# A change to a kernel

A Trainium2 kernel in raw Bass. Each change is traced through the code before it is run; then its result is given, and at the end why.

## The inputs

From the reference program:

~~~python
kernel_name = 'mk_flamingo_gated_d2_seqx_r4_af06a6'
~~~

The reference program's inputs, by name, type and shape:

~~~text
x: float32 [2, 1024, 256]
ctx_2048: float32 [2, 77, 512]
mask_BxS2_if0: int32 [2, 77]
g_xattn: float32 [2]
g_ffn: float32 [2]
L0_xattn_W_in: float32 [256, 256]
L0_xattn_b_in: float32 [256]
L0_xattn_g_res: float32 [256]
L0_xattn_g_init: float32 [512]
L0_ffn_Wr: float32 [256, 8]
L0_ffn_br: float32 [8]
L0_ffn_W1: float32 [8, 256, 1024]
L0_ffn_b1: float32 [8, 1024]
L0_ffn_W2: float32 [8, 1024, 256]
L0_ffn_b2: float32 [8, 256]
L1_xattn_w_qkv: float32 [768, 256]
L1_xattn_w_proj: float32 [256, 256]
L1_xattn_b_proj: float32 [256]
L1_ffn_gate_w: float32 [32, 256]
L1_ffn_w1: float32 [32, 256, 192]
L1_ffn_w3: float32 [32, 256, 192]
L1_ffn_w2: float32 [32, 192, 256]
L1_ffn_e_bias: float32 [32]
~~~

## The kernel

This version passes the check below. Parts that the changes do not touch are left out, as marked.

~~~python
from contextlib import ExitStack, contextmanager
import numpy as np
import concourse.bass as bass
from concourse import mybir
F32 = mybir.dt.float32
BF16 = mybir.dt.bfloat16
F16 = mybir.dt.float16
U32 = mybir.dt.uint32
I32 = mybir.dt.int32
ALU = mybir.AluOpType
ACT = mybir.ActivationFunctionType
AX = mybir.AxisListType
P = 128
B, S, D = 2, 1024, 256
DK = D // P
NTOK = B * S
NTILE = NTOK // P
TPB = S // P
CL, CD = 77, 512
HB = 512
# ... lines 21 to 26 left out
HEADS, HD = 16, D // 16
GH = 4
NGRP = B * HEADS // GH
KEYS = CL + S
MT = 1 + TPB
QB = (0, 0, 1, 1, 0, 2)
KB = (0, 1, 0, 1, 2, 0)
XCH = 4
CNTB, DEPB = 4, 3
QROWS = len(QB) * HD
AROWS = QROWS + 3
# ... lines 38 to 58 left out
YG_AT = XG_AT + XRING * D * 4
# ... lines 60 to 63 left out
class Chain:
    def __init__(self, eng, sem, carrier=None):
        self.eng, self.sem, self.base, self.k, self.it, self.per, self.carrier = eng, sem, 0, 0, None, 0, carrier
# ... lines 67 to 74 left out
    def turns(self, it, per, times):
        self.base, self.k, self.it, self.per = self.base + self.k, 0, it, per
        yield
        assert self.k == per, (self.k, per)
        self.base, self.k, self.it = self.base + per * times, 0, None
# ... lines 80 to 98 left out
def make_env(nc, ctx, a, out):
# ... lines 100 to 107 left out
    e.sem = new_semaphore
# ... lines 109 to 140 left out
    e.ps = ctx.enter_context(nc.psum_tensor("ps", [P, 8, HB], F32))
# ... lines 142 to 145 left out
    e.qp = dram("q_parts", [3, D, NTOK], BF16)
    e.kp = dram("k_parts", [3, D, B, KEYS], BF16)
# ... lines 148 to 189 left out
def prepare(e):
    nc, a, ps = e.nc, e.a, e.ps
    sem = e.sem
# ... lines 193 to 223 left out
    iota_t = e.xg[:].rearrange("p a b -> p (a b)")[0:CL, 0:S]
# ... lines 225 to 236 left out
    with nc.Block() as block:
        @block.sync
        def _(sp):
            def load(dst, src, loaded):
                sp.dma_start(dst, src, allow_slow_non_contiguous=True).then_inc(loaded, 16)
# ... lines 242 to 247 left out
            for c in range(XCH):
                tiles = slice(c * NTILE // XCH, (c + 1) * NTILE // XCH)
# ... lines 250 to 257 left out
        def _(pool):
# ... lines 259 to 265 left out
            g.iota(iota_t, pattern=[[1, S]], base=0, channel_multiplier=0, allow_small_or_imprecise_dtypes=True)
# ... lines 267 to 270 left out
            for k, w in enumerate(decay):
# ... lines 272 to 282 left out
        def _(pe):
            def turns(first, end):
                for n in range(first, end):
                    src, rows = turn[n][0:2]
                    if n >= NTR:
                        pe.wait_ge(tr_done, n - NTR + 1)
                    nc.tensor.transpose(ps[:, TRB + n % NTR, 0:rows], src, e.ident[0:rows, 0:rows]).then_inc(tr_raw, 1)
# ... lines 290 to 299 left out
            for b in range(B):
                pe.wait_ge(begun_ready, b + 1)
                for h in range(S // HB):
                    nc.tensor.matmul(ps[0:CL, CNTB + 2 * b + h, :], counts_bc[:, b, :], begun[:, b, h * HB:(h + 1) * HB], start=True, stop=True)
        @block.scalar
        def _(act):
            def copies(first, end):
                for n in range(first, end):
                    rows, dst, scale = turn[n][1:]
                    act.wait_ge(tr_raw, n + 1)
                    if scale is None:
                        nc.scalar.activation(dst, ps[:, TRB + n % NTR, 0:rows], ACT.Copy).then_inc(tr_done, 1)
                    else:
                        nc.scalar.activation(dst, ps[:, TRB + n % NTR, 0:rows], ACT.Copy, scale=scale).then_inc(tr_done, 1)
# ... lines 314 to 323 left out
        def _(dve):
# ... lines 325 to 339 left out
            ch(v.tensor_scalar(wrap, bidx, 0.0, float(S), ALU.is_lt, ALU.mult))
# ... lines 341 to 344 left out
            ch(v.tensor_reduce(copies, same, AX.X, ALU.add))
# ... lines 346 to 401 left out
def chunk_moments(ch, v, e, c):
    tiles = slice(c * CHUNK, (c + 1) * CHUNK)
# ... lines 404 to 410 left out
def chunk_shift(ch, v, e, c):
    tiles = slice(c * CHUNK, (c + 1) * CHUNK)
# ... lines 413 to 415 left out
def mix_and_score(e):
    nc, ps, sem = e.nc, e.ps, e.sem
    xn_ready, xT_raw, xT_ready = sem("mix_xn_ready"), sem("mix_xT_raw"), sem("mix_xT_ready")
# ... lines 419 to 426 left out
    XB, ZB, MB, LB = 0, 2, 4, 6
# ... lines 428 to 435 left out
    with nc.Block() as block:
# ... lines 437 to 447 left out
        def _(dve):
# ... lines 449 to 451 left out
            for b in range(B):
                ch(v.tensor_scalar(e.plug[0:CL, b * S:(b + 1) * S], ps[0:CL, CNTB + 2 * b:CNTB + 2 * b + 2, :].rearrange("p a b -> p (a b)"), -1.0, 0.0, ALU.add, ALU.max))
# ... lines 454 to 481 left out
        def _(pe):
            for s in range(STEPS_ALL):
                i = s
                if i < NTILE:
                    pe.wait_ge(xn_ready, i + 1)
                    if i >= 2:
                        pe.wait_ge(xT_ready, i - 1)
                    for k in range(DK):
                        last = nc.tensor.transpose(ps[:, XB + i % 2, k * P:(k + 1) * P], xn[:, i % U, k * P:(k + 1) * P], e.ident[:])
                    last.then_inc(xT_raw, 1)
                j = s - LAG
                if 0 <= j < NTILE:
                    pe.wait_ge(xT_ready, j + 1)
# ... lines 495 to 521 left out
        def _(act):
            for s in range(STEPS_ALL):
# ... lines 524 to 529 left out
                if 0 <= j < NTILE:
# ... lines 531 to 533 left out
                    nc.scalar.activation(xT[:, j % 2, :, :].rearrange("p k t -> p (k t)"), ps[:, XB + j % 2, 0:D], ACT.Copy).then_inc(xT_ready, 1)
# ... lines 535 to 552 left out
def route(e, layer):
    nc, ps, sem = e.nc, e.ps, e.sem
# ... lines 555 to 577 left out
    assert layer == 0 or free[0][1] >= E1_SCRATCH
# ... lines 579 to 604 left out
    with nc.Block() as block:
# ... lines 606 to 644 left out
        def _(dve):
# ... lines 646 to 680 left out
            if layer == 0:
                dve.wait_ge(act_out, 1)
                ch(v.tensor_reduce(tot, w, AX.X, ALU.add))
# ... lines 684 to 698 left out
            for k in range(kk):
                ch(v.tensor_tensor(work, chosen[:, k], place, ALU.mult))
                ch(v.tensor_reduce(slot[:, :, k], work, AX.X, ALU.add))
# ... lines 702 to 720 left out
            ch(v.tensor_reduce(first, below, AX.X, ALU.add))
# ... lines 722 to 753 left out
def move_tiles0(e, pool, gathered, tcol_ready, y_ready, y_stored):
# ... lines 755 to 762 left out
    def scatter(j, r):
        if isinstance(j, int) and j < 0:
# ... lines 765 to 767 left out
        if not (isinstance(j, int) and j == 0):
# ... lines 769 to 787 left out
def experts0_to_router1(e):
    nc, ps, sem = e.nc, e.ps, e.sem
    gathered = [sem(f"e0_gathered{r}") for r in range(RING0)]
    x_turned, xT_ready = sem("e0_x_turned"), sem("e0_xT_ready")
# ... lines 792 to 797 left out
    assert ZEROS * (NT0 - 1) == NT1 * D
# ... lines 799 to 803 left out
    XB, HB0, YB = 0, 1, 5
    def at_least(j, n):
        return not isinstance(j, int) or j >= n
# ... lines 807 to 811 left out
    with nc.Block() as block:
# ... lines 813 to 818 left out
        def _(sp):
            def body(j, r, turn, first, last):
# ... lines 821 to 824 left out
                if isinstance(j, int) and j == 0:
# ... lines 826 to 835 left out
        def _(pe):
# ... lines 837 to 839 left out
            def turn_x(j, r, turn):
                pe.wait_ge(gathered[r], turn * 16 + 16)
                for k in range(DK):
                    last = nc.tensor.transpose(ps[:, XB, k * P:(k + 1) * P], e.xg[:, r, k * P:(k + 1) * P], e.ident[:])
                last.then_inc(x_turned, 1)
            def up(j, r, turn):
                pe.wait_ge(w1_in[r % 2], turn * (RING0 // 2 * 16) + (r // 2 + 1) * 16)
                pe.wait_ge(xT_ready, j + 1)
# ... lines 848 to 876 left out
        def _(act):
            def copy_x(j, r):
                act.wait_ge(x_turned, j + 1)
                nc.scalar.activation(xT[:, r % 2].rearrange("p k t -> p (k t)"), ps[:, XB, 0:D], ACT.Copy).then_inc(xT_ready, 1)
# ... lines 881 to 895 left out
        def _(dve):
# ... lines 897 to 904 left out
            def next_column(j, r):
                if not isinstance(j, int) or j + RING0 < NT0:
                    dve.wait_ge(x_turned, j + 1)
                    token_column(e, dve, j + RING0, r, tcol_ready)
            def body(j, r, turn, first, last):
# ... lines 910 to 917 left out
                if not first:
                    out(j - 1, (r - 1) % RING0, turn if r else turn - 1, isinstance(j, int) and j <= RING0)
# ... lines 920 to 928 left out
def experts1(e):
    nc, ps, sem = e.nc, e.ps, e.sem
# ... lines 931 to 933 left out
    x_turned, xT_ready = sem("e1_x_turned"), sem("e1_xT_ready")
# ... lines 935 to 939 left out
    gate_step, summed, added, stored = sem("e1_gate_step"), sem("e1_summed"), sem("e1_added"), sem("e1_stored")
# ... lines 941 to 944 left out
    assert o <= E1_SCRATCH
    XB, GB, UB, YB = 0, 2, 4, 6
# ... lines 947 to 953 left out
    rows = [e.carve(at, [D]) for at in range(YG_AT, LOGITS1_AT - D * 4 + 1, D * 4)]
    rows += [e.carve(at, [D], base=e.scr) for at in range(E1_SCRATCH, NTILE * D * 4, D * 4)]
    rows += [e.xg[:, r, :] for r in range(RING1)]
    rows += [e.carve(LOGITS1_AT + n * D * 4, [D]) for n in range(2)]
    assert len(rows) >= NQ, len(rows)
    def yg(i, k):
        return rows[k * NTILE + i]
    def chunk(j, n):
        return ps[:, GB + j % 2, 0:P] if n == 0 else ps[:, UB + j % 2, (n - 1) * P:n * P]
    with nc.Block() as block:
# ... lines 964 to 1004 left out
        def _(pe):
            def turn_x(j):
                pe.wait_ge(gathered[j % XRING], j // XRING * 16 + 16)
                for k in range(DK):
                    last = nc.tensor.transpose(ps[:, XB + j % 2, k * P:(k + 1) * P], xg[:, j % XRING, k * P:(k + 1) * P], e.ident[:])
                last.then_inc(x_turned, 1)
            def gate_up(j, r):
                pe.wait_ge(w13_in[r], j // RING1 * 32 + 32)
                pe.wait_ge(xT_ready, j + 1)
# ... lines 1014 to 1018 left out
            def down(j):
# ... lines 1020 to 1023 left out
                for k, n in enumerate((IA, IB_PAD)):
# ... lines 1025 to 1046 left out
        def _(act):
            def copy_x(j):
# ... lines 1049 to 1051 left out
                nc.scalar.activation(xT[:, j % 2].rearrange("p k t -> p (k t)"), ps[:, XB + j % 2, 0:D], ACT.Copy).then_inc(xT_ready, 1)
# ... lines 1053 to 1064 left out
            for i in range(NTILE):
                act.wait_ge(added, i + 1)
                act.dma_start(o[:, i, :], e.x[:, i, :]).then_inc(stored, 16)
            act.wait_ge(stored, 16 * NTILE)
        @block.vector
        def _(dve):
# ... lines 1071 to 1085 left out
            for k in range(kk):
                ins = v.tensor_reduce(w[:, :, k], scores[:, k].rearrange("p (i e) -> p i e", e=E1), AX.X, ALU.add)
            ch(ins)
            ch(v.tensor_reduce(tot, w, AX.X, ALU.add))
# ... lines 1090 to 1092 left out
            v.tensor_reduce(latest, ps[0:NQ, YB, 0:P], AX.X, ALU.max).then_inc(need_max, 1)
# ... lines 1094 to 1105 left out
            for j in range(NT1 - 2, NT1 + RING1):
                out(j)
            def add(i, k):
                done = (k * NTILE + i) - NTILE + 1
                if k > 0:
                    dve.wait_ge(summed, done)
                v.scalar_tensor_tensor(e.x[:, i, :], yg(i, k), e.gate[:, i, k:k + 1], e.x[:, i, :], ALU.mult, ALU.add).then_inc(summed if k < kk - 1 else added, 1)
            for k in range(kk):
                for p in range(NTILE // 2):
                    dve.wait_ge(got[k][p], 32)
                    add(2 * p, k)
                    add(2 * p + 1, k)
def attention_buffers(e):
    def place(start, end):
        at = [start]
        def buf(shape, dt=F32):
            got = e.carve(at[0], shape, dt)
            at[0] += int(np.prod(shape)) * (2 if dt in (BF16, F16) else 4)
            assert at[0] <= end, (at[0], end)
            return got
        return buf
    k_at = TOP - GH * (KEYS + 1) * 2
    assert k_at >= e.free0
    q_aug0 = place(e.b2_at, e.wqkv_at)([2, GH, HB], BF16)
    k_aug0 = place(k_at, TOP)([GH, KEYS + 1], BF16)
    v_at = ATT0 + B * MT * D * 4
    e.v_all = place(ATT0, v_at)([B, MT, D])
    buf = place(v_at, e.b2_at)
    e.xn_a = buf([4, D]); e.xT_a = buf([2, DK, HB]); e.parts = [buf([4, 3, HB], BF16), e.carve(0, [4, 3, HB], BF16, base=e.scr)]; e.left = buf([4, HB])
    buf = place(v_at, e.b2_at)
    e.q_aug = [q_aug0, buf([2, GH, HB], BF16)]
    e.k_aug = [k_aug0, buf([GH, KEYS + 1], BF16)]
    prob1 = buf([GH, HB])
    e.v_g = [buf([MT, GH, HD + 1]) for _ in range(2)]
    e.oT = buf([HB])
    buf = place(e.wqkv_at, k_at)
    e.prob = [buf([GH, HB]), prob1]
    e.mx = buf([2 * GH, TPB // 2, 3]).rearrange("p (c h) t k -> p c h t k", c=2); e.row_max = buf([GH, TPB // 2]); e.neg_all = buf([P], BF16); e.rest = buf([GH, TPB // 2]); e.negT = buf([P], BF16)
    e.neg = e.neg_all[:, 0:3 * GH * TPB // 2].rearrange("p (n h t) -> p n h t", n=3, h=GH)
    e.rec = buf([TPB // 2, GH])
    e.sums = buf([TPB // 2, GH, HD + 1])
    e.att = e.carve(0, [NTILE, D], base=e.scr)
def combine_and_project(e, y_ready, y_stored):
    nc, ps, sem, a = e.nc, e.ps, e.sem, e.a
    step, var_ready, std_ready, shift_ready = (sem("qkv_" + n) for n in ("step", "var", "std", "shift"))
    xn_ready, xT_raw, xT_ready, v_raw, v_done = (sem("qkv_" + n) for n in ("xn_ready", "xT_raw", "xT_ready", "v_raw", "v_done"))
    unit_raw, part0, left1, part1, unit_done = (sem("qkv_" + n) for n in ("unit_raw", "part0", "left1", "part1", "unit_done"))
# ... lines 1153 to 1158 stand in the diff
    kp = e.kp.rearrange("c (k p) b t -> k p b c t", p=P)
    SCALE = (float(HD) ** -0.5, 1.0)
    XB, VB, UB = 0, 2, 4
    kk = K0
    got = [sem(f"qkv_got{i}") for i in range(NTILE)]
    summed, added = sem("qkv_summed"), sem("qkv_added")
    yg = e.carve(YG0, [NTILE, kk, D])
    wturn = later_turns(e)
    w_raw, w_done = sem("qkv_w_raw"), sem("qkv_w_done")
    NTR = 4
    def gpsimd(pool):
        def third_parts(c, w):
            for n in range(4):
                pool.wait_ge(part1, (c + 1) * 4 + n + 1)
                nc.gpsimd.tensor_tensor(e.parts[c % 2][:, n, 2, 0:w], e.left[:, n, 0:w], e.parts[c % 2][:, n, 1, 0:w], ALU.subtract).then_inc(unit_done, 1)
        third_parts(-1, CL)
        for c in range(CH):
            third_parts(c, HB)
    def sync(sp):
        sp.wait_ge(y_stored, 16 * NT0)
        y = e.y[0][0:NTOK * kk, :].rearrange("(k i p) d -> p i k d", k=kk, p=P)
        for i in range(NTILE):
            sp.dma_start(yg[:, i, :, :], y[:, i, :, :]).then_inc(got[i], 16)
        for n in range(4):
            sp.wait_ge(unit_done, n + 1)
# ... lines 1184 to 1194 stand in the diff
                pe.wait_ge(w_done, n - NTR + 1)
            nc.tensor.transpose(ps[:, XB + n % NTR, 0:rows], src, e.ident[0:rows, 0:rows]).then_inc(w_raw, 1)
        pe.wait_ge(w_done, len(wturn))
        pe.wait_ge(y_ready, NT0)
        for n in range(4):
            nc.tensor.transpose(ps[:, UB + n, 0:CL], e.ctx[:, n // DK, (n % DK) * P:(n % DK + 1) * P], e.ident[0:CL, 0:CL]).then_inc(unit_raw, 1)
        def turn(c):
            for u in range(U):
                i = c * U + u
                pe.wait_ge(xn_ready, i + 1)
                if i >= 2:
                    pe.wait_ge(xT_ready, i - 1)
# ... lines 1207 to 1216 stand in the diff
                for k in range(DK):
                    last = nc.tensor.matmul(ps[:, VB + i % 2, 0:D], e.xT_a[:, c % 2, k, u * P:(u + 1) * P], e.wqkvT[:, k, 2 * D:3 * D], start=(k == 0), stop=(k == DK - 1))
                last.then_inc(v_raw, 1)
            if c + 1 < CH:
                turn(c + 1)
            for n in range(4):
                pe.wait_ge(left1, c * 4 + n + 1)
# ... lines 1224 to 1229 stand in the diff
            nc.scalar.activation(dst, ps[:, XB + n % NTR, 0:rows], ACT.Copy).then_inc(w_done, 1)
        def root(c):
            act.wait_ge(var_ready, c + 1)
            nc.scalar.activation(e.std[:, c * CHUNK:(c + 1) * CHUNK], e.ve[:, c * CHUNK:(c + 1) * CHUNK], ACT.Sqrt).then_inc(std_ready, 1)
        def norm(c):
            act.wait_ge(shift_ready, c + 1)
            for u in range(U):
                i = c * U + u
                if c > 0:
                    act.wait_ge(xT_raw, i - U + 1)
                nc.scalar.activation(e.xn_a[:, u, :], e.x[:, i, :], ACT.Identity, scale=e.rstd[:, i:i + 1], bias=e.shift[:, i:i + 1]).then_inc(xn_ready, 1)
        def copy(c):
            for u in range(U):
                i = c * U + u
                act.wait_ge(xT_raw, i + 1)
                nc.scalar.activation(e.xT_a[:, c % 2, :, u * P:(u + 1) * P], ps[:, XB + i % 2, 0:D].rearrange("p (k t) -> p k t", k=DK), ACT.Copy).then_inc(xT_ready, 1)
        def first_parts(c, w):
            for n in range(4):
                i = (c + 1) * 4 + n
                act.wait_ge(unit_raw, i + 1)
                if c > 0:
                    act.wait_ge(stored[c % 2][n], (c + 1) // 2 * 16)
                nc.scalar.activation(e.parts[c % 2][:, n, 0, 0:w], ps[:, UB + n, 0:w], ACT.Copy, scale=SCALE[n // DK] if c >= 0 else 1.0).then_inc(part0, 1)
        def second_parts(c, w):
            for n in range(4):
                act.wait_ge(left1, (c + 1) * 4 + n + 1)
                nc.scalar.activation(e.parts[c % 2][:, n, 1, 0:w], e.left[:, n, 0:w], ACT.Copy).then_inc(part1, 1)
        first_parts(-1, CL)
        second_parts(-1, CL)
        for c in range(2):
            root(c)
            norm(c)
            copy(c)
        for c in range(CH):
            first_parts(c, HB)
            if c + 2 < CH:
                root(c + 2)
            second_parts(c, HB)
            if c + 2 < CH:
                norm(c + 2)
                copy(c + 2)
    def vector(dve):
        v = nc.vector
        ch = Chain(dve, step)
        for b in range(B):
            v.tensor_copy(e.v_all[0:CL, b, 0, :], e.ctx[:, b, D:2 * D])
        v.tensor_scalar(e.bproj, e.bproj, e.tg[:, 1:2], None, ALU.mult)
        def combined(c, tiles):
            for i in tiles:
                dve.wait_ge(got[i], 16)
                v.scalar_tensor_tensor(e.x[:, i, :], yg[:, i, 0, :], e.gate[:, i, 0:1], e.x[:, i, :], ALU.mult, ALU.add).then_inc(summed, 1)
            for i in tiles:
                dve.wait_ge(summed, i + 1)
                v.scalar_tensor_tensor(e.x[:, i, :], yg[:, i, 1, :], e.gate[:, i, 1:2], e.x[:, i, :], ALU.mult, ALU.add).then_inc(added, 1)
            for i in tiles:
                dve.wait_ge(added, i + 1)
                ins = v.bn_stats(e.stats[:, i, :], e.x[:, i, :])
            if i % CHUNK == CHUNK - 1:
                ch(ins)
                chunk_moments(ch, v, e, c).then_inc(var_ready, 1)
        def shifts(c):
            dve.wait_ge(std_ready, c + 1)
            chunk_shift(ch, v, e, c).then_inc(shift_ready, 1)
        def left(c, n, w):
            dve.wait_ge(part0, (c + 1) * 4 + n + 1)
            if c >= 0:
# ... lines 1296 to 1304 stand in the diff
            left(-1, n, CL)
        for c in range(2):
            i = c * CHUNK
            combined(c, (i, i + 1))
            combined(c, (i + 2, i + 3))
            shifts(c)
        values(0)
        for c in range(CH):
            i = (c + 2) * CHUNK
# ... lines 1314 to 1326 stand in the diff
                values(c + 1)
    programs = Memory()
    programs.v_done, programs.left1, programs.unit_raw = v_done, left1, unit_raw
    programs.gpsimd, programs.sync, programs.tensor, programs.scalar, programs.vector = gpsimd, sync, tensor, scalar, vector
    return programs
def store_chunk(e, sp, c):
    qp = e.qp.rearrange("c (k p) t -> k p c t", p=P)
    kp = e.kp.rearrange("c (k p) b t -> k p b c t", p=P)
    b, t0 = divmod(c * HB, S)
    for n in range(4):
        sp.wait_ge(e.unit_done, (c + 1) * 4 + n + 1)
        dst = qp[n, :, :, c * HB:(c + 1) * HB] if n < DK else kp[n - DK, :, b, :, CL + t0:CL + t0 + HB]
# ... lines 1339 to 1347 stand in the diff
        sp.dma_start(e.q_aug[u][rows, 0, :, :], qv[cq, gg, :, :, bass.ds(b * S, HB)]).then_inc(e.loaded[u], 16)
# ... lines 1349 to 1358 stand in the diff
LATE, NEXT, AHEAD = 0, 1, 2
HALF_AT, PREV_AT = MT + 1, 1
INVERT = 3
SPREAD = (2, 3, 4, 4, 3, 4, 3, 4, 4, 3, 3, 4, 4, 3, 4, 4, 4, 4)
SPLIT_AT = {LATE: 5, NEXT: 14}
BEFORE = 3 * GH
SPREAD_FIRST = (3, 3, 3, 3, 4, 4) + (4,) * 12
SPLIT_AT_FIRST = {LATE: 6, NEXT: 14}
def attend(e, project):
    nc, ps, sem = e.nc, e.ps, e.sem
# ... lines 1369 to 1375 stand in the diff
    bias_added, pad_set = sem("at_bias_added"), sem("at_pad_set")
# ... lines 1377 to 1382 stand in the diff
        if isinstance(g, int) and g == 0:
            return PROLOGUE
        return g * PER_GROUP + (HT + HT // 2)
    def maxima_before(g):
        if isinstance(g, int) and g == 0:
            return MAXES + BEFORE
        return g * (2 * MAXES) + (MAXES + MAXES // 2)
    def groups(eng, body):
        for g in range(NGRP):
            body(g, g % 2, g == 0, g == NGRP - 1)
    def key_rows(mt):
        return (0, CL) if mt == 0 else (CL + (mt - 1) * P, P)
    def half(which, g, u):
        return (g, u, 1) if which == LATE else (g + 1, 1 - u, which - NEXT)
    def maxima_at(s, first, last):
        spread = SPREAD_FIRST if first else SPREAD
        late = MAXES - BEFORE if first else MAXES // 2
        for pos in range(sum(spread[:s]), sum(spread[:s + 1])):
            which = LATE if pos < late else NEXT if pos < late + MAXES else AHEAD
            if not (last and which != LATE):
                yield pos, which, pos + MAXES - late if which == LATE else pos - late - (which - NEXT) * MAXES
    def split_at(s, first, last):
        return [which for which, at in (SPLIT_AT_FIRST if first else SPLIT_AT).items() if at == s and not (last and which != LATE)]
    def odds_at(s, first, last):
        for which in split_at(s - 1, first, last):
            yield "turn", which, 0
        for pos, which, n in maxima_at(s, first, last):
            if n % (2 * GH) == 2 * GH - 1:
                yield "ctx", which, n // (2 * GH)
        if s == PREV_AT and not first:
            yield "half", 1, 0
        if s == HALF_AT:
            yield "half", 0, 0
    class Odds:
        def __init__(self):
            self.base, self.n = 0, 0
        def at(self, base):
            self.base, self.n = base, 0
        def next(self):
            self.n += 1
            return self.base + (self.n - 1)
    def projections_stored(eng):
        for n in range(2):
            for unit in range(4):
                eng.wait_ge(e.qkv_stored[n][unit], 16 * (NTOK // HB // 2 + n))
    def sync(sp):
        def maxima(g, u, c):
            sp.wait_ge(negT_ready, g * 2 + (1 + c))
            for n in range(3):
                sp.dma_start(e.q_aug[u][QROWS + n:QROWS + n + 1, c].rearrange("o h (t n) -> o (h t) n", n=P),
                             e.negT[n * GH * HT:(n + 1) * GH * HT, :]).then_inc(max_in[c], 16)
        store_chunk(e, sp, NTOK // HB - 1)
        projections_stored(sp)
        maxima(0, 0, 0)
        def body(g, u, first, last):
            if not last:
                if not first:
                    sp.wait_ge(s_raw, g * (GH * STEPS))
                load_group(e, sp, g + 1, 1 - u)
# ... lines 1442 to 1447 left out
    def gpsimd(pool):
# ... lines 1449 to 1451 left out
        pool.wait_ge(e.unit_done, 4 * (NTOK // HB + 1))
        for u in range(2):
            ch(g_.memset(e.v_g[u][:, :, :, HD:HD + 1], 1.0))
        ch(g_.memset(e.neg_all, 0.0))
        def values(g, u):
            b, gg = batch_of(g)
            cols = e.v_all[:, b, :, bass.ds(gg * (GH * HD), GH * HD)]
            g_.tensor_copy(e.v_g[u][0:CL, 0, :, 0:HD], cols[0:CL, 0, :].rearrange("p (h r) -> p h r", h=GH)).then_inc(v_ready, 1)
            for mt in range(1, MT):
                pool.wait_ge(v_ready, g * MT + mt)
                pool.sem_inc(carrier, 1)
                g_.tensor_copy(e.v_g[u][:, mt, :, 0:HD], cols[:, mt, :].rearrange("p (h r) -> p h r", h=GH)).then_inc(v_ready, 1)
# ... lines 1464 to 1466 left out
            ch(g_.tensor_scalar(e.rest, e.row_max, -1.0, None, ALU.mult))
            ch(g_.tensor_scalar(e.neg[:, 0], e.rest, 1.0, None, ALU.mult))
            ch(g_.tensor_tensor(e.rest, e.rest, e.neg[:, 0], ALU.subtract))
            ch(g_.tensor_scalar(e.neg[:, 1], e.rest, 1.0, None, ALU.mult))
            g_.tensor_tensor(e.neg[:, 2], e.rest, e.neg[:, 1], ALU.subtract).then_inc(neg_ready, 1)
        def normalise(b, gg, c, count):
            pool.wait_ge(half_inverted, count)
            pool.sem_inc(carrier, 1)
            for t in range(HT):
                ins = g_.tensor_tensor(e.att[:, b * TPB + (c * HT + t), bass.ds(gg * (GH * HD), GH * HD)].rearrange("p (h r) -> p h r", h=GH),
                                       e.sums[:, t, :, 0:HD], e.rec[:, t, :].unsqueeze(2).broadcast_to([P, GH, HD]), ALU.mult)
                if t < HT - 1:
                    ch(ins)
            ins.then_inc(half_done, 1)
        values(0, 0)
        projections_stored(pool)
        pool.wait_ge(v_ready, MT)
        for u in range(2):
            g_.memset(e.k_aug[u][QROWS:AROWS, :, :], 1.0).then_inc(ones_set, 1)
            pool.wait_ge(ones_set, u + 1)
        negate(0, 0)
        for i in range(NTILE):
            last = g_.tensor_tensor(e.x[:, i, :], e.x[:, i, :], e.bproj, ALU.add)
        last.then_inc(bias_added, 1)
        pool.wait_ge(bias_added, 1)
        g_.memset(e.w2b[IB:IB_PAD, :, 1, :], 0.0).then_inc(pad_set, 1)
        pool.wait_ge(pad_set, 1)
        def body(g, u, first, last):
            if not last:
                if not first:
                    pool.wait_ge(pv_done, g * STEPS)
                    pool.sem_inc(carrier, 1)
                values(g + 1, 1 - u)
            if not first:
                normalise(*batch_of(g - 1), 1, g * 2)
            negate(g, 1)
            normalise(*batch_of(g), 0, g * 2 + 1)
            if not last:
                negate(g + 1, 0)
        groups(pool, body)
        normalise(*batch_of(NGRP - 1), 1, NGRP * 2)
    def tensor(pe):
        odds = Odds()
        def odd():
            n = odds.next()
            if not (isinstance(n, int) and n == 0):
                pe.wait_ge(misc_done, n)
# ... lines 1514 to 1519 stand in the diff
                pe.wait_ge(max_done, before)
            nc.tensor.matmul(ps[:, MAXB + pos % NMAXB, :], e.q_aug[u][0:QROWS, c, h, t * P:(t + 1) * P],
                             e.k_aug[u][0:QROWS, h, CL + k * HB:CL + (k + 1) * HB], start=True, stop=True).then_inc(max_raw, 1)
        def context_max(u, c, t):
            odd()
            for h in range(GH):
                ins = nc.tensor.matmul(ps[:, MB, h * CL:(h + 1) * CL], e.q_aug[u][0:QROWS, c, h, t * P:(t + 1) * P],
                                       e.k_aug[u][0:QROWS, h, 0:CL], start=True, stop=True)
            ins.then_inc(misc_raw, 1)
        def turn_maxima(g, c):
            pe.wait_ge(neg_ready, g * 2 + (1 + c))
            odd()
            nc.tensor.transpose(ps[:, MB, 0:P // 2].bitcast(BF16), e.neg_all, e.identb[:]).then_inc(misc_raw, 1)
        def turn_half(count):
            pe.wait_ge(half_out, count)
            odd()
            for t in range(HT):
                ins = nc.tensor.transpose(ps[:, MB, t * P:(t + 1) * P], e.oT[:, t * P:(t + 1) * P], e.ident[:])
            ins.then_inc(misc_raw, 1)
        def weigh(g, u, s):
            mt = s % MT
            k0, rows = key_rows(mt)
            pe.wait_ge(p_ready, g * (GH * STEPS) + GH * (s + 1))
            if mt == 0 and not (isinstance(g, int) and g == 0 and s == 0):
                pe.wait_ge(half_out, g * 2 + s // MT)
            for h in range(GH):
                ins = nc.tensor.matmul(ps[h * 32:h * 32 + HD + 1, AB, :], e.v_g[u][0:rows, mt, h, :], e.prob[s % 2][0:rows, h, :],
                                       start=(mt == 0), stop=(mt == MT - 1))
            ins.then_inc(pv_done, 1)
        def score(g, u, s, h):
            c, mt = divmod(s, MT)
            k0, rows = key_rows(mt)
            n = s * GH + h
            if not (isinstance(g, int) and g == 0 and n < NSB):
                pe.wait_ge(p_ready, g * (GH * STEPS) + (n - NSB + 1))
            nc.tensor.matmul(ps[0:rows, SB + n % NSB, :], e.k_aug[u][0:AROWS, h, k0:k0 + rows],
                             e.q_aug[u][0:AROWS, c, h, :], start=True, stop=True).then_inc(s_raw, 1)
# ... lines 1557 to 1565 stand in the diff
            if n % (2 * GH) == 2 * GH - 1:
                context_max(0, c, n // (2 * GH))
            if pos == TURN_FIRST:
                turn_maxima(0, 0)
        def body(g, u, first, last):
            odds.at(misc_before(g))
            before = maxima_before(g)
            pe.wait_ge(v_ready, g * MT + MT)
            for s in range(STEPS):
                if s % MT == 0:
                    pe.wait_ge(max_in[s // MT], g * (16 * 3) + 16 * 3)
                todo = list(maxima_at(s, first, last))
                skip = 2 if s == 0 and not first else 0
                def maxima(slot):
                    at = slot - skip
# ... lines 1581 to 1587 stand in the diff
                score(g, u, s, 0)
                for what, which, n in odds_at(s, first, last):
                    if what == "turn":
                        hg, hu, c = half(which, g, u)
                        turn_maxima(hg, c)
                maxima(0)
                score(g, u, s, 1)
                maxima(1)
                if s > 0:
                    weigh(g, u, s - 1)
                elif not first:
                    weigh(g - 1, 1 - u, STEPS - 1)
                score(g, u, s, 2)
                maxima(2)
                score(g, u, s, 3)
                maxima(3)
                for what, which, n in odds_at(s, first, last):
                    if what == "ctx":
                        hg, hu, c = half(which, g, u)
                        context_max(hu, c, n)
                    if what == "half":
                        turn_half(g * 2 + 1 - which)
        pe.wait_ge(ones_set, 2)
        pe.wait_ge(psum_set, 1)
        groups(pe, body)
        weigh(NGRP - 1, (NGRP - 1) % 2, STEPS - 1)
        turn_half(NGRP * 2)
    def scalar(act):
        odds = Odds()
        def out(count):
            act.wait_ge(pv_done, count * MT)
            nc.scalar.activation(e.oT, ps[:, AB, :], ACT.Copy).then_inc(half_out, 1)
        def turned(count):
            act.wait_ge(misc_raw, odds.next() + 1)
            if not (isinstance(count, int) and count == 1):
                act.wait_ge(half_done, count - 1)
            o = ps[:, MB, :].rearrange("p (t h c) -> p t h c", t=HT, h=GH)
            nc.scalar.activation(e.sums, o[:, :, :, 0:HD + 1], ACT.Copy).then_inc(misc_done, 1)
        def body(g, u, first, last):
            odds.at(misc_before(g))
            for s in range(STEPS):
                rows = key_rows(s % MT)[1]
                for h in range(GH):
                    act.wait_ge(s_raw, g * (GH * STEPS) + (s * GH + h + 1))
                    if h == 0 and not (isinstance(g, int) and g == 0 and s < 2):
                        act.wait_ge(pv_done, g * STEPS + (s - 1))
                    nc.scalar.activation(e.prob[s % 2][0:rows, h, :], ps[0:rows, SB + (s * GH + h) % NSB, :], ACT.Exp).then_inc(p_ready, 1)
# ... lines 1635 to 1646 left out
        for what, which, n in odds_at(STEPS - 1, False, True):
            odds.next()
        turned(NGRP * 2)
    def vector(dve):
        v = nc.vector
        odds = Odds()
        dve.wait_ge(project.left1, 4 * (NTOK // HB + 1))
        v.memset(ps[:, AB, :], 0.0).then_inc(psum_set, 1)
        def maximum(c, n, pos, before):
            th, k = divmod(n, 2)
            t, h = divmod(th, GH)
            dve.wait_ge(max_raw, before + (pos + 1))
            v.tensor_reduce(e.mx[:, c, h, t, k:k + 1], ps[:, MAXB + pos % NMAXB, :], AX.X, ALU.max).then_inc(max_done, 1)
        def context_max(c, t):
            dve.wait_ge(misc_raw, odds.next() + 1)
            v.tensor_reduce(e.mx[:, c, :, t, 2], ps[:, MB, 0:GH * CL].rearrange("p (h c) -> p h c", h=GH), AX.X, ALU.max).then_inc(misc_done, 1)
        def row_max(g, c):
            dve.wait_ge(max_done, g * (2 * MAXES) + (c + 1) * MAXES)
            dve.wait_ge(misc_done, odds.base + odds.n)
            if not (isinstance(g, int) and g == 0 and c == 0):
                dve.wait_ge(neg_ready, g * 2 + c)
            v.tensor_reduce(e.row_max, e.mx[:, c], AX.X, ALU.max).then_inc(rows_max, 1)
        def invert(count, use):
            dve.wait_ge(misc_done, use + 1)
            if not (isinstance(count, int) and count == 1):
                dve.wait_ge(half_done, count - 1)
            v.reciprocal(e.rec, e.sums[:, :, :, HD]).then_inc(half_inverted, 1)
        def turned(g, c):
            dve.wait_ge(misc_raw, odds.next() + 1)
            if not (isinstance(g, int) and g == 0 and c == 0):
                dve.wait_ge(max_in[1 - c], g * (16 * 3) + c * (16 * 3))
            v.tensor_copy(e.negT[0:3 * GH * HT, :], ps[0:3 * GH * HT, MB, 0:P // 2].bitcast(BF16)).then_inc(negT_ready, 1)
            v.engine_nop().then_inc(misc_done, 1)
        def body(g, u, first, last):
            odds.at(misc_before(g))
            before = maxima_before(g)
            for s in range(STEPS):
                order = list(odds_at(s, first, last))
                todo = list(maxima_at(s, first, last))
                for which in split_at(s, first, last):
                    hg, _, c = half(which, g, u)
                    row_max(hg, c)
                for what, which, n in odds_at(s - INVERT, first, last):
                    if what == "half":
                        invert(g * 2 + 1 - which, half_use)
                for i, (pos, which, n) in enumerate(todo):
                    if i == 1 or len(todo) == 1:
                        for what, which_, n_ in order:
                            if what == "turn":
                                hg, _, c = half(which_, g, u)
                                turned(hg, c)
                    maximum(half(which, g, u)[2], n, pos, before)
                for what, which, n in order:
                    if what == "turn" and not todo:
                        hg, _, c = half(which, g, u)
                        turned(hg, c)
                    if what == "ctx":
                        context_max(half(which, g, u)[2], n)
# ... lines 1705 to 1712 stand in the diff
            if pos == MAXES - 1:
                row_max(0, 0)
            if pos == TURN_FIRST:
                turned(0, 0)
        groups(dve, body)
        invert(NGRP * 2, odds.next())
    programs = Memory()
    programs.half_done = half_done
    programs.gpsimd, programs.sync, programs.tensor, programs.scalar, programs.vector = gpsimd, sync, tensor, scalar, vector
    return programs
def next_of(g, u):
    return (g + 1 - (1 - u)) // 2
def project_and_score(e, attention):
    nc, ps, sem = e.nc, e.ps, e.sem
    aT_raw, aT_ready, o_raw, x_new = (sem("pj_" + n) for n in ("aT_raw", "aT_ready", "o_raw", "x_new"))
    var_ready, std_ready, shift_ready, step = (sem("pj_" + n) for n in ("var", "std", "shift", "step"))
    zn_ready, zT_raw, zT_ready = sem("pj_zn_ready"), sem("pj_zT_raw"), sem("pj_zT_ready")
    lg_raw, lg_done, zn_stored = sem("pj_lg_raw"), sem("pj_lg_done"), sem("pj_zn_stored")
    LAG, BEHIND = 2, 2 * CHUNK
    STATS_AT = CHUNK - 1 + LAG + 1
    AB, ZB, OB, LB = 0, 2, 4, 6
    aT = e.ysb[:].rearrange("p u (k t) -> p u k t", k=DK)
    zT = e.xg[:].rearrange("p u (k t) -> p u k t", k=DK)
    zn = e.att
    e.logits = e.carve(LOGITS1_AT, [NTILE, E1])
    STEPS_ALL = NTILE + BEHIND + LAG
    def sync(sp):
        for i in range(NTILE):
            sp.wait_ge(zn_ready, i + 1)
            sp.dma_start(e.xn[1][i * P:(i + 1) * P, :], zn[:, i, :]).then_inc(zn_stored, 16)
        sp.wait_ge(zn_stored, 16 * NTILE)
    def tensor(pe):
        pe.wait_ge(attention.half_done, NGRP * 2)
        for s in range(STEPS_ALL):
            i = s
            if i < NTILE:
                if i >= 2:
                    pe.wait_ge(aT_ready, i - 1)
                for k in range(DK):
                    last = nc.tensor.transpose(ps[:, AB + i % 2, k * P:(k + 1) * P], e.att[:, i, k * P:(k + 1) * P], e.ident[:])
                last.then_inc(aT_raw, 1)
            j = s - LAG
            if 0 <= j < NTILE:
                pe.wait_ge(aT_ready, j + 1)
                if j >= 2:
                    pe.wait_ge(x_new, j - 1)
                for k in range(DK):
# ... lines 1760 to 1843 left out
def kernel(**inputs):
# ... lines 1845 to 1849 left out
    out = nc.dram_tensor("out", (B, S, D), F32, kind="ExternalOutput").ap()
    flamingo_block(nc, out, **aps)
    return run_bass_kernel_spmd(nc, [arrays], core_ids=[0]).results[0]["out"]
~~~

## The check

Each version is built for the chip and then run in the instruction-level simulator with its race detector on. The run must end, and the outputs must be finite and agree with the reference within bounds. A version can fail by a data race, a semaphore race, a deadlock, NaN or inf, wrong values, a read of memory that it has not written, or a refusal by the build. The simulator fills memory that was never written with NaN and refuses most reads of bytes that still belong to an earlier tile.

## Change 1, to the kernel above

~~~diff
--- before.py
+++ after.py
@@ -1153,6 +1153,7 @@
     stored = e.qkv_stored = [[sem(f"qkv_stored{n}_{u}") for u in range(4)] for n in range(2)]
     e.loaded = [sem(f"at_loaded{u}") for u in range(2)]
     e.q2_loaded = [sem(f"at_q2_loaded{u}") for u in range(2)]
+    e.first_loaded, e.max_raw, e.max_done = sem("at_first_loaded"), sem("at_max_raw"), sem("at_max_done")
     e.unit_done = unit_done
     U = 4
     CH = NTOK // HB
@@ -1184,11 +1185,10 @@
             sp.dma_start(kp[n % DK, :, n // DK, :, 0:CL], e.parts[1][:, n, :, 0:CL]).then_inc(stored[1][n], 16)
         for c in range(CH - 1):
             store_chunk(e, sp, c)
-            if (c + 1) * HB == S:
-                for n in range(4):
-                    sp.wait_ge(stored[0][n], 16 * (c // 2 + 1))
-                    sp.wait_ge(stored[1][n], 16 * (1 + (c + 1) // 2))
-                load_group(e, sp, 0, 0)
+            if c == 0:
+                load_first_half(e, sp)
+            if c == 1:
+                load_second_half(e, sp)
     def tensor(pe):
         for n, (src, rows, dst) in enumerate(wturn):
             if n >= NTR:
@@ -1207,10 +1207,21 @@
                 for k in range(DK):
                     last = nc.tensor.transpose(ps[:, XB + i % 2, k * P:(k + 1) * P], e.xn_a[:, u, k * P:(k + 1) * P], e.ident[:])
                 last.then_inc(xT_raw, 1)
+        def first_maxima(places):
+            for pos in places:
+                if pos == 0:
+                    pe.wait_ge(xT_ready, NTILE)
+                    pe.wait_ge(e.first_loaded, 16 * 2 * len(QB))
+                if pos >= 2:
+                    pe.wait_ge(e.max_done, pos - 1)
+                t, h = divmod(pos, GH)
+                nc.tensor.matmul(ps[:, XB + pos % 2, :], e.q_aug[0][0:QROWS, 0, h, t * P:(t + 1) * P],
+                                 e.k_aug[0][0:QROWS, h, CL:CL + HB], start=True, stop=True).then_inc(e.max_raw, 1)
         turn(0)
         for c in range(CH):
             for u in range(U):
                 i = c * U + u
+                first_maxima(EARLY_VALUES.get((c, u), ()))
                 pe.wait_ge(xT_ready, i + 1)
                 if i >= 2:
                     pe.wait_ge(v_done, i - 1)
@@ -1224,6 +1235,7 @@
                 for k in range(DK):
                     last = nc.tensor.matmul(ps[:, UB + n, :], e.wqkvT[:, k, n * P:(n + 1) * P], e.xT_a[:, c % 2, k, :], start=(k == 0), stop=(k == DK - 1))
                 last.then_inc(unit_raw, 1)
+                first_maxima(EARLY_UNITS.get((c, n), ()))
     def scalar(act):
         for n, (src, rows, dst) in enumerate(wturn):
             act.wait_ge(w_raw, n + 1)
@@ -1296,9 +1308,15 @@
                 dve.wait_ge(unit_done, c * 4 + n + 1)
             v.scalar_tensor_tensor(e.left[:, n, 0:w], ps[:, UB + n, 0:w], SCALE[n // DK] if c >= 0 else 1.0, e.parts[c % 2][:, n, 0, 0:w],
                                    ALU.mult, ALU.subtract).then_inc(left1, 1)
+        def first_maxima(places):
+            for pos in places:
+                t, h = divmod(pos, GH)
+                dve.wait_ge(e.max_raw, pos + 1)
+                v.tensor_reduce(e.mx[:, 0, h, t, 0:1], ps[:, XB + pos % 2, :], AX.X, ALU.max).then_inc(e.max_done, 1)
         def values(c):
             for u in range(U):
                 i = c * U + u
+                first_maxima(EARLY_VALUES.get((c, u), ()))
                 dve.wait_ge(v_raw, i + 1)
                 v.tensor_copy(e.v_all[:, i // TPB, 1 + i % TPB, :], ps[:, VB + i % 2, 0:D]).then_inc(v_done, 1)
         for n in range(4):
@@ -1314,13 +1332,16 @@
             if c + 2 < CH:
                 combined(c + 2, (i, i + 1))
             left(c, 0, HB)
+            first_maxima(EARLY_UNITS.get((c, 0), ()))
             if c + 2 < CH:
                 combined(c + 2, (i + 2,))
             left(c, 1, HB)
+            first_maxima(EARLY_UNITS.get((c, 1), ()))
             if c + 2 < CH:
                 combined(c + 2, (i + 3,))
-            left(c, 2, HB)
-            left(c, 3, HB)
+            for n in (2, 3):
+                left(c, n, HB)
+                first_maxima(EARLY_UNITS.get((c, n), ()))
             if c + 2 < CH:
                 shifts(c + 2)
             if c + 1 < CH:
@@ -1339,9 +1360,10 @@
         sp.dma_start(dst, e.parts[c % 2][:, n, :, :]).then_inc(e.qkv_stored[c % 2][n], 16)
 def batch_of(g):
     return g // (NGRP // B), g % (NGRP // B)
+def group_sources(e):
+    return (e.qp.rearrange("c (g h r) t -> c g r h t", h=GH, r=HD), e.kp.rearrange("c (g h r) b t -> c g r h b t", h=GH, r=HD))
 def load_group(e, sp, g, u):
-    qv = e.qp.rearrange("c (g h r) t -> c g r h t", h=GH, r=HD)
-    kv = e.kp.rearrange("c (g h r) b t -> c g r h b t", h=GH, r=HD)
+    qv, kv = group_sources(e)
     b, gg = batch_of(g)
     for n, (cq, ck) in enumerate(zip(QB, KB)):
         rows = slice(n * HD, (n + 1) * HD)
@@ -1349,10 +1371,31 @@
         sp.dma_start(e.k_aug[u][rows, :, 0:KEYS], kv[ck, gg, :, :, b, :]).then_inc(e.loaded[u], 16)
     for n, cq in enumerate(QB):
         sp.dma_start(e.q_aug[u][n * HD:(n + 1) * HD, 1, :, :], qv[cq, gg, :, :, bass.ds(b * S + HB, HB)]).then_inc(e.q2_loaded[u], 16)
+def load_first_half(e, sp):
+    qv, kv = group_sources(e)
+    for sem, count in ((e.qkv_stored[1][0], 16), (e.qkv_stored[0][0], 16), (e.qkv_stored[0][DK], 16)):
+        sp.wait_ge(sem, count)
+    for n, (cq, ck) in enumerate(zip(QB, KB)):
+        rows = slice(n * HD, (n + 1) * HD)
+        sp.dma_start(e.q_aug[0][rows, 0, :, :], qv[cq, 0, :, :, 0:HB]).then_inc(e.first_loaded, 16)
+        sp.dma_start(e.k_aug[0][rows, :, 0:CL + HB], kv[ck, 0, :, :, 0, 0:CL + HB]).then_inc(e.first_loaded, 16)
+def load_second_half(e, sp):
+    qv, kv = group_sources(e)
+    for sem in (e.qkv_stored[1][0], e.qkv_stored[1][DK]):
+        sp.wait_ge(sem, 32)
+    for n, ck in enumerate(KB):
+        sp.dma_start(e.k_aug[0][n * HD:(n + 1) * HD, :, CL + HB:KEYS], kv[ck, 0, :, :, 0, CL + HB:KEYS]).then_inc(e.loaded[0], 16)
+    for n, cq in enumerate(QB):
+        sp.dma_start(e.q_aug[0][n * HD:(n + 1) * HD, 1, :, :], qv[cq, 0, :, :, HB:S]).then_inc(e.q2_loaded[0], 16)
+def loads_of(g, u):
+    return (next_of(g, u) + 1) * (2 * 16 * len(QB)) - (16 * len(QB) if u else 0)
 def load_w2(e, eng, ex):
     w = e.a["L1_ffn_w2"][ex:ex + W2_TURN]
     eng.dma_start(e.w2b[0:IA, ex:ex + W2_TURN, 0, :], w[:, 0:IA].rearrange("e p d -> p e d")).then_inc(e.w2_in, 16)
     eng.dma_start(e.w2b[0:IB, ex:ex + W2_TURN, 1, :], w[:, IA:I1].rearrange("e p d -> p e d")).then_inc(e.w2_in, 16)
+EARLY = 16
+EARLY_UNITS = {(2, 0): (0,), (2, 1): (1, 2), (2, 2): (3,), (2, 3): (4, 5), (3, 0): (8, 9), (3, 1): (10, 11), (3, 2): (12, 13), (3, 3): (14, 15)}
+EARLY_VALUES = {(3, 1): (6,), (3, 3): (7,)}
 STEPS = 2 * MT
 HT = TPB // 2
 MAXES = 2 * GH * HT
@@ -1369,7 +1412,8 @@
     loaded, q2_loaded = e.loaded, e.q2_loaded
     max_in = [sem(f"at_max_in{c}") for c in range(2)]
     v_ready, ones_set, psum_set = sem("at_v_ready"), sem("at_ones_set"), sem("at_psum_set")
-    max_raw, max_done, misc_raw, misc_done = (sem("at_" + n) for n in ("max_raw", "max_done", "misc_raw", "misc_done"))
+    max_raw, max_done = e.max_raw, e.max_done
+    misc_raw, misc_done = sem("at_misc_raw"), sem("at_misc_done")
     rows_max, neg_ready, negT_ready = sem("at_rows_max"), sem("at_neg_ready"), sem("at_negT_ready")
     step, carrier = sem("at_step"), sem("at_carrier")
     s_raw, p_ready, pv_done = sem("at_s_raw"), sem("at_p_ready"), sem("at_pv_done")
@@ -1377,6 +1421,8 @@
     half_out, half_inverted, half_done = (sem("at_half_" + n) for n in ("out", "inverted", "done"))
     MAXB, NMAXB, SB, NSB, AB, MB = 0, 3, 3, 3, 6, 7
     PARTS = len(QB)
+    assert EARLY == GH * HT
+    first_order = [(0, 2 * th) for th in range(GH * HT)] + [(0, 2 * th + 1) for th in range(GH * HT)] + [(1, n) for n in range(BEFORE)]
     TURN_FIRST = MAXES + BEFORE // 2 - 1
     PROLOGUE, PER_GROUP = HT + BEFORE // (2 * GH) + 1, TPB + 4
     def misc_before(g):
@@ -1514,6 +1560,8 @@
         def maximum(g, u, c, n, pos, before):
             th, k = divmod(n, 2)
             t, h = divmod(th, GH)
+            if isinstance(g, int) and g == 0 and c == 0 and pos == EARLY:
+                pe.wait_ge(max_done, EARLY)
             if pos >= NMAXB:
                 pe.wait_ge(max_done, before + (pos - NMAXB + 1))
             elif pos == 0 and not (isinstance(before, int) and before == 0):
@@ -1557,9 +1605,9 @@
         odds.at(0)
         pe.wait_ge(project.v_done, NTILE)
         pe.wait_ge(project.left1, 4 * (NTOK // HB + 1))
-        pe.wait_ge(loaded[0], 16 * PARTS * 2)
-        for pos in range(MAXES + BEFORE):
-            c, n = divmod(pos, MAXES)
+        pe.wait_ge(loaded[0], 16 * PARTS)
+        for pos in range(EARLY, MAXES + BEFORE):
+            c, n = first_order[pos]
             if pos == MAXES:
                 pe.wait_ge(q2_loaded[0], 16 * PARTS)
             maximum(0, 0, c, n, pos, 0)
@@ -1581,7 +1629,7 @@
                     for pos, which, n in todo[at:] if slot == GH - 1 else todo[at:at + 1] if at >= 0 else ():
                         hg, hu, c = half(which, g, u)
                         if which == NEXT and n == 0:
-                            pe.wait_ge(loaded[hu], next_of(g, u) * (16 * PARTS * 2) + 16 * PARTS * 2)
+                            pe.wait_ge(loaded[hu], loads_of(g, u))
                         if which == AHEAD and n == 0:
                             pe.wait_ge(q2_loaded[hu], next_of(g, u) * (16 * PARTS) + 16 * PARTS)
                         maximum(hg, hu, c, n, pos, before)
@@ -1705,8 +1753,8 @@
                     if what == "half":
                         half_use = odds.next()
         odds.at(0)
-        for pos in range(MAXES + BEFORE):
-            c, n = divmod(pos, MAXES)
+        for pos in range(EARLY, MAXES + BEFORE):
+            c, n = first_order[pos]
             maximum(c, n, pos, 0)
             if n % (2 * GH) == 2 * GH - 1:
                 context_max(c, n // (2 * GH))
~~~

### Trace

1. Hunks in order.
 - `first_loaded`, `max_raw` and `max_done` are created in the projection.
 - `sync` swaps `load_group(e, sp, 0, 0)` for `load_first_half` after chunk 0 and `load_second_half` after chunk 1.
 - PE gets `first_maxima`, using banks `XB + pos % 2` (0, 1), `q_aug[0]` and `k_aug[0]`, called in the values and units loops.
 - DVE gets `first_maxima`, writing `e.mx[:, 0, h, t, 0:1]`, at matching points.
 - `group_sources`, the two loaders, `loads_of`, `EARLY` and the two tables are new.
 - `attend` reuses the semaphores, adds `first_order`, starts its prologue at 16, and changes the `loaded` thresholds and adds a `max_done` wait.

2. Does `load_first_half` read stored DRAM? Group 0 is heads 0..3, features 0..63, all in k = 0. Queries of chunk 0 come from unit 0, keys from unit DK = 2. Context stores go to `kp[n % DK, :, n // DK, :, 0:CL]`, so batch 0, k = 0 is n = 0 in `stored[1][0]`. The waits are `qkv_stored[1][0]`, `[0][0]` and `[0][DK]` at 16. Could another increment fill the 16? Chunk 1 also increments `stored[1][0]`, but SP issues that store after this function, and chunk 2's store is later still. Each 16 has one source. One store carries all three parts, so every `cq` and `ck` is covered.

3. `load_second_half` needs chunk 1's unit 0 (q) and unit 2 (k). `stored[1][0]` and `stored[1][2]` each hold 16 from context plus 16 from chunk 1, and the wait is 32. Chunk 3 is stored in `attend`'s `sync`, later on SP. Closed.

4. Shapes. `q_aug[0][rows, 0]` is [16, 4, 512], as is `qv[cq, 0, :, :, 0:HB]`. The key pieces are 0:589 and 589:1101, tiling 0:KEYS without overlap. PE reads CL:CL+HB = 77:589, only the first piece, while the second loads. Each run is at least 1024 bytes, above the 512-byte line under which the Trainium skill describes read-modify-write by the DMA engine. The later memset of `k_aug` touches partitions 96..98, while loads touch 0..95.

5. Destinations are written sooner. The old load followed store 1, hence `left(1, 3)` and all of `combined(3, ...)`. The new first load follows store 0, while `yg` tiles 12..15 are still to be read. Does `yg` overlap `q_aug0` (8192 bytes ending at `wqkv_at`) or `k_aug0` (4·1102·2 = 8816 bytes ending at TOP)? The definitions of `YG0`, `b2_at` and `TOP` are left out. The printed lines only give `assert k_at >= e.free0` and SP's opening wait `y_stored`, which ends layer 0's experts. No overlap is shown; this stays a residual risk.

6. `e.mx` is also written sooner, while `wqkvT` is still read by PE. `mx` follows `prob[0]` (4·512·4 = 8192 bytes) at `wqkv_at`. A [2, 768] fp32 `wqkvT` is 6144 bytes, so one that starts at `wqkv_at` ends before `mx`. Its exact address is left out, so this too is residual.

7. PSUM banks 0 and 1. Last earlier users are the transposes of `turn(3)`, issued on PE at c = 2 before the units, and ACT's copies. Position 0 waits `xT_ready, NTILE` = 16. ACT runs `copy(3)` at the end of its c = 1 iteration, then moves to `first_parts(2)`, so the count of 16 does not need any early maximum. Position pos ≥ 2 waits `max_done` ≥ pos − 1, which means position pos − 2 in the same bank was read. Position 1 uses bank 1 and relies on the same wait at position 0. Values use banks 2, 3 and units 4..7, so no other engine meets banks 0 and 1.

8. Deadlock, c = 2. PE: unit 0, pos 0; unit 1, pos 1, 2; unit 2, pos 3; unit 3, pos 4, 5. DVE: `left(2,0)`, 0; `left(2,1)`, 1, 2; `left(2,2)`, 3; `left(2,3)`, 4, 5. Pos 2 waits `max_done` 1, so `left(2,0)` must run; unit 0 is already issued, and ACT's `first_parts(2)` waits `stored[0][0]` 16 from chunk 0. Pos 5 waits 4, that is pos 3 after `left(2,2)`; unit 2 is issued.

9. c = 3 values: PE places pos 6 before tile 13 and pos 7 before tile 15, and DVE does the same in `values(3)`. Pos 6 waits 5, met by pos 4 after `left(2,3)`. Units: pos 8 waits 7, and pos 9 waits 8, that is pos 7, which DVE takes before tile 15's copy. Pos 10 waits 9: pos 8 after `left(3,0)`, whose unit PE issued, with ACT waiting `stored[1][0]` 32 from chunk 1. Pos 15 waits 14, that is pos 13 after `left(3,2)`. No cycle. SP's loads need only chunks 0 and 1, so PE's `first_loaded` wait of 16·2·6 = 192 is reached without help from chunk 2.

10. Attend prologue. `first_order` gives 16 entries with k = 0, 16 with k = 1, then 12 of c = 1, a total of 44 = MAXES + BEFORE. Early `divmod(pos, GH)` gives the same (t, h) as n = 2·pos. Position 16 uses bank 1 and waits `max_done` 16, covering early pos 15 in that bank. Position 17 uses bank 2 after `project.v_done` 16. Position 18 uses bank 0 after `max_done` 16. Position 19 waits 17, the reader of 16 in bank 1. The modulus change from 2 to 3 is covered.

11. Contexts fire at n = 7, 15, 23, 31 for c = 0 and n = 7 for c = 1, on both PE and DVE: five, plus one turn at pos 37, matching PROLOGUE = 4 + 1 + 1. `row_max(0, 0)` at pos 31 waits `max_done` 32, met by 16 early plus 16 late reductions. The `mx` entries with k = 0 come from the early ones on the same engine with a semaphore wait between.

12. `loaded`. Buffer 0 gets 96 for group 0, and PE waits 16·6 = 96. Group 1: u = 0, hu = 1, `next_of` 0, `loads_of` 192, the full load of buffer 1. Group 2: u = 1, `next_of` 1, 384 − 96 = 288 = 96 + 192. Last, g = 6: u = 0, `next_of` 3, 768 = 4·192. `q2_loaded` still gets 96 per group.

13. New names. `e.max_raw` and `e.max_done` are set while `combine_and_project` is built; `attend` takes its result as `project`, so it comes later. `e.mx` and `e.q_aug` come from `attention_buffers`, whose `xn_a` and `parts` the projection already uses. The removed waits on all units covered heads that group 0 does not read.

14. Forecast: orders, banks and counts close. The riskiest new access is the first maximum into bank 0 reading the early loads; `pe.wait_ge(xT_ready, NTILE)` and the `first_loaded` wait of 192 close it. What remains is unseen placement of `yg` and `wqkvT` against the earlier writes, which would show as a data race. A pass is the likelier result.

Verdict before the run: it passes the check (chance of passing: 76 in 100).

### Result

The version passed the check. It also gave the right result on a Trainium2 chip.

## Why change 1 passed

A near version failed with a semaphore race:

~~~text
SemaphoreRace: PE (I-4392) waits for semaphore $142 at_loaded1 >= 96, which can be met by SP (I-2624) (incremented it to 16), SP (I-2625) (incremented it to 32), SP (I-2626) (incremented it to 48), SP (I-2627) (incremented it to 64), SP (I-2628) (incremented it to 80), SP (I-2629) (incremented it to 96) and also by SP (I-2630) (incremented it to 112), SP (I-2631) (incremented it to 128), SP (I-2632) (incremented it to 144), SP (I-2633) (incremented it to 160), SP (I-2634) (incremented it to 176), SP (I-2635) (incremented it to 192): on hardware the wait may pass after either.
~~~

From that version to this one:

~~~diff
--- before.py
+++ after.py
@@ -1389,5 +1389,5 @@
         sp.dma_start(e.q_aug[0][n * HD:(n + 1) * HD, 1, :, :], qv[cq, 0, :, :, HB:S]).then_inc(e.q2_loaded[0], 16)
 def loads_of(g, u):
-    return (next_of(g, u) + 1) * (2 * 16 * len(QB)) - (0 if u else 16 * len(QB))
+    return (next_of(g, u) + 1) * (2 * 16 * len(QB)) - (16 * len(QB) if u else 0)
 def load_w2(e, eng, ex):
     w = e.a["L1_ffn_w2"][ex:ex + W2_TURN]
~~~

The early loading makes the two buffers' `loaded` counts unequal, and `loads_of` is where this could most easily have broken. Group 0 now puts only six increments on `loaded[0]`: the key pieces in `load_second_half`, 6·16 = 96. The twelve DMAs of `load_first_half` count on `first_loaded`, and the six second-half query loads count on `q2_loaded[0]`. Every `load_group` still adds twelve, 192.

So buffer 1 needs multiples of 192, and buffer 0 needs 96 less than such a multiple. `(16 * len(QB) if u else 0)` gives this, because `u` is the current group's buffer and the load is for `1 - u`. With u = 0 the first wait is 192 on `loaded[1]`; with u = 1 it is 384 − 96 = 288 = 96 + 192 on `loaded[0]`.

The near version swapped the two cases. At u = 0 it waited for 96 on `at_loaded1`, the wait in the message. Twelve unordered DMAs, I-2624 to I-2635, raise that semaphore to 192, so six may satisfy it while others have not landed. The rule is in the message, and the Trainium skill's DMA page agrees: intermediate values do not tell which bytes have landed. At u = 1 it would have asked 384 where 288 is reached by then, likely a hang (not run).

The trace in hindsight. The forecast was right. Step 12 decided it: it ran `loads_of` for both buffers and obtained 192, 288 and, for g = 6, 768, each equal to what the loads add. Steps 2 and 3 closed the partial DRAM waits, and steps 7 to 10 the shared banks and wait cycles; their counts stand on recounting. One detail in step 5 is not supported by the printed lines: it has `q_aug0` ending at `wqkv_at`, but they start it at `b2_at` and only assert that it ends no later than `wqkv_at`. Steps 5 and 6 rested on left-out placements, and step 6 assumed the shape and type of `wqkvT`. The pass settles for the simulator that the earlier loads and the earlier `e.mx` writes met no race, and the chip run gave the right result; the addresses themselves remain unprinted. Step 14 named the first maximum as riskiest, while the near run broke at the step 12 count.

To carry over. When a change splits one buffer's first DMA load over several semaphores, recount every later cumulative wait on each buffer's semaphore, checking whether the index in the formula names the current buffer or the one being loaded. A wait must count every DMA increment on that semaphore that is ordered neither after the wait nor after the increments it counts, and must not exceed the total reached by then, as 288 = 96 + 192 does here.
